# A change to a kernel

A Trainium2 kernel in raw Bass. Each change is traced through the code before it is run; then its result is given, and at the end why.

## The inputs

From the reference program:

~~~python
kernel_name = 'mk_xattn_ffn_d2_seqx_r8_e82ec3'
~~~

The reference program's inputs, by name, type and shape:

~~~text
x: float32 [32, 128, 128]
ctx_1024: float32 [32, 128, 128]
mask_BxS2_bf1: bool [32, 128]
L0_xattn_Wq: float32 [128, 128]
L0_xattn_bq: float32 [128]
L0_xattn_Wk: float32 [128, 128]
L0_xattn_bk: float32 [128]
L0_xattn_Wv: float32 [128, 128]
L0_xattn_bv: float32 [128]
L0_xattn_Wo: float32 [128, 128]
L0_xattn_bo: float32 [128]
L0_ffn_waff: float32 [8, 128]
L0_ffn_W1: float32 [8, 128, 512]
L0_ffn_b1: float32 [8, 512]
L0_ffn_W2: float32 [8, 512, 128]
L0_ffn_b2: float32 [8, 128]
L0_ffn_affinity_threshold: float32 []
L1_xattn_ln1_s: float32 [128]
L1_xattn_ln1_b: float32 [128]
L1_xattn_lnc_s: float32 [128]
L1_xattn_lnc_b: float32 [128]
L1_xattn_Wq: float32 [128, 1024]
L1_xattn_Wkv: float32 [128, 2048]
L1_xattn_null_kv: float32 [2, 64]
L1_xattn_Wo: float32 [1024, 128]
L1_xattn_lno_s: float32 [128]
L1_xattn_lno_b: float32 [128]
L1_ffn_w_gate: float32 [512, 128]
L1_ffn_w_up: float32 [512, 128]
L1_ffn_w_down: float32 [128, 512]
~~~

## The kernel

This version passes the check below. Parts that the changes do not touch are left out, as marked.

~~~python
from contextlib import ExitStack
import concourse.bass as bass
from concourse import mybir
ALU = mybir.AluOpType
ACT = mybir.ActivationFunctionType
BF16 = mybir.dt.bfloat16
F32 = mybir.dt.float32
I32 = mybir.dt.int32
U32 = mybir.dt.uint32
AX_X = mybir.AxisListType.X
P = 128
EPS_BLOCK = 1e-5
EPS_L1 = 1e-6
def wait(eng, sem, value):
    if isinstance(value, int) and value <= 0:
        return
    eng.wait_ge(sem, value)
# ... lines 18 to 27 left out
def routing_state(nc, space, ctx):
    B, E, G = 32, 8, 8
    def sb(name, shape, dt=F32):
        return space.enter_context(nc.sbuf_tensor("r_" + name, shape, dt))
# ... lines 32 to 47 left out
def attention_routing_block(nc, ctx, space, consts, x, ctxT, w, wr, x_res, xn2, stats2, psum, dram):
    B, S, D = x.shape
    H = 16
    HD = D // H
    Q4 = 4
    E = 8
# ... lines 54 to 65 left out
    def sb(name, shape, dt=F32):
        return space.enter_context(nc.sbuf_tensor(name, shape, dt))
# ... lines 68 to 71 left out
    wq, wk, wv, wo = (sb(f"l0_w{n}", [P, D]) for n in "qkvo")
    bq, bk = sb("l0_bq", [P, 1]), sb("l0_bk", [P, 1])
    bv, bo_row = sb("l0_bv", [P, 1]), sb("l0_bo", [P, D])
# ... lines 75 to 79 left out
    xb = sb("l0_xb", [P, 2, D])
    xn = sb("l0_xn", [P, 2, D])
# ... lines 82 to 89 left out
    on = sb("l0_on", [P, D])
# ... lines 91 to 116 left out
    def sync_part(sp, after_first_loads):
        def load_x(i):
            a, z = LOADS[i]
            sp.dma_start(x_res[:, a:z, :], x[a:z].rearrange("b p d -> p b d")).then_inc(xc_ld[i] if i else x0_ld, 16)
# ... lines 121 to 131 left out
    def scalar_loads(act):
        act.dma_start(wk[:], w["Wk"]).then_inc(w_in, 16)
        act.dma_start(wq[:], w["Wq"]).then_inc(w_in, 16)
# ... lines 135 to 151 left out
    def pool_part(g, after_setup, before_loop):
# ... lines 153 to 158 left out
        def x_norm(b, s):
# ... lines 160 to 162 left out
            nc.gpsimd.tensor_scalar(xn[:, s, :], x_res[:, b, :], mv[:, s, 0:1], rs[:, s, 1:2],
                                    ALU.subtract, ALU.mult).then_inc(xn_ready, 1)
        def x_plus(b, s):
# ... lines 166 to 169 left out
            nc.gpsimd.tensor_tensor(xb[:, s, :], x_res[:, b, :], bo_row[:], ALU.add).then_inc(xb_ready, 1)
# ... lines 171 to 185 left out
        def route_norm(r):
# ... lines 187 to 194 left out
            nc.gpsimd.tensor_scalar(xn2[:, r, :], x_res[:, r, :], stats2[:, r, 0:1], rt["rs2"][:, r:r + 1],
                                    ALU.subtract, ALU.mult).then_inc(rsem["xn2"], 1)
        def denominators(q):
# ... lines 198 to 202 left out
            nc.gpsimd.tensor_scalar(spread, stats2[:, cols, 1], float(D), None, ALU.mult).then_inc(den_seq, 1)
# ... lines 204 to 259 left out
    def tensor_part(pe, expert_sums_part):
# ... lines 261 to 281 left out
        def projections(b, s):
# ... lines 283 to 291 left out
            q = nc.tensor.matmul(qp[:, 2 * S:3 * S], wq[:], xT[:, s, :], start=True, stop=True)
# ... lines 293 to 376 left out
        def o_transpose(b, s):
            pe.wait_ge(on_ready, 2 * b + 2)
            nc.tensor.transpose(yp[:, 0:S], on[:], ident[:]).then_inc(outp_done, 1)
# ... lines 380 to 447 left out
    def scalar_part(act, after_exps):
# ... lines 449 to 453 left out
        def x_copy(b, s):
# ... lines 455 to 457 left out
            nc.scalar.copy(xT[:, s, :], first_x(b)).then_inc(xT_ready, 1)
        def route_copy(r):
            act.wait_ge(rsem["xnt"], r + 1)
            wait(act, rsem["num_done"], r - 1)
            nc.scalar.copy(rt["xnT"][:, r % 2, :], xnp[r >= LATE]).then_inc(rsem["xnT"], 1)
        def k_copy(b, s):
# ... lines 464 to 467 left out
            nc.scalar.activation(kT[:, b % 3, :], (first_k[b] if b < 2 else xp)[:, S:2 * S], ACT.Identity, bias=bk[:], scale=1.0).then_inc(kT_ready, 1)
        def v_copy(b, s):
# ... lines 470 to 473 left out
            nc.scalar.copy(v[:, b % 4, :, 0:HD], (first_v[b] if b < 2 else xp)[:, 3 * S:4 * S].rearrange("p (h d) -> p h d", h=H)).then_inc(v_ready, 1)
        def exps(b, s, k):
            act.wait_ge(t_done, 4 * b + k + 1)
            wait(act, pv_done, 4 * b + k - 3)
            nc.scalar.activation(pT[:, k, :], tp[k], ACT.Exp, scale=SCALE).then_inc(exp_ready, 1)
        def pv_copy(b, s):
            act.wait_ge(pv_done, 4 * b + 4)
            wait(act, outp_done, 3 * (b - 2) + 1)
            nc.scalar.copy(oev[:, s, :], yp).then_inc(oev_ready, 1)
        def o_copy(b, s):
            act.wait_ge(outp_done, 3 * b + 2)
            wait(act, outp_done, 3 * b)
            nc.scalar.copy(oT[:], yp[:, 0:S]).then_inc(oT_ready, 1)
        act.wait_ge(cst, consts["n_ready"])
        nc.scalar.activation(rt["ones"][:], ident[:], ACT.Identity, bias=1.0, scale=0.0).then_inc(rsem["wsq"], 1)
# ... lines 489 to 522 left out
    def vector_part(dve):
        def x_stats(b, s):
            x_loaded(dve, b)
            nc.vector.bn_stats(bn[:, s, :], x_res[:, b, :]).then_inc(mv_done, 1)
# ... lines 527 to 529 left out
        def x_norm(b, s):
            dve.wait_ge(rs_done, 2 * b + 2)
            nc.vector.tensor_scalar(xn[:, s, :], x_res[:, b, :], mv[:, s, 0:1], rs[:, s, 1:2],
                                    ALU.subtract, ALU.mult).then_inc(xn_ready, 1)
# ... lines 534 to 547 left out
        def choose_reciprocal(q):
# ... lines 549 to 551 left out
            nc.vector.reciprocal(rt["tmp"][:, 0:n, :], rt["den"][:, q % 2, 0:n, :]).then_inc(seq, 1)
        def choose_affinity(q):
# ... lines 554 to 560 left out
            nc.vector.tensor_reduce(rt["mval"][:, cols], aff, AX_X, ALU.max).then_inc(seq, 1)
# ... lines 562 to 570 left out
        def choose_expert(q):
# ... lines 572 to 575 left out
            nc.vector.tensor_reduce(smax, score, AX_X, ALU.max).then_inc(seq, 1)
            dve.wait_ge(seq, first + 6)
            nc.vector.tensor_tensor(rt["tcrb"][:, cols, :], score, smax.unsqueeze(2).broadcast_to(shape), ALU.is_equal).then_inc(seq, 1)
        def choose_seen(q):
# ... lines 580 to 584 left out
            nc.vector.tensor_reduce(rt["gsum"][:], tcr.rearrange("p b e -> p e b"), AX_X, ALU.add).then_inc(seq, 1)
# ... lines 586 to 613 left out
        def locate_position(q):
# ... lines 615 to 617 left out
            nc.vector.tensor_reduce(rt["posf"][:, cols], rt["place"][:, 0:n, :], AX_X, ALU.add).then_inc(seq, 1)
# ... lines 619 to 623 left out
        def maxima(b, s, k):
# ... lines 625 to 627 left out
            nc.vector.tensor_reduce(mx[:, s, Q4 * k:Q4 * k + Q4], maxp[k % 2].rearrange("p (h t) -> p h t", h=Q4),
                                    AX_X, ALU.max).then_inc(mx_ready, 1)
        def normalise(b, s):
            dve.wait_ge(outp_done, 3 * b + 1)
            o3 = yp.rearrange("p (h c) -> p h c", h=H)
            nc.vector.reciprocal(rden[:], o3[:, :, HD]).then_inc(on_ready, 1)
            dve.wait_ge(on_ready, 2 * b + 1)
            wait(dve, outp_done, 3 * (b - 1) + 2)
            nc.vector.tensor_tensor(on[:].rearrange("p (h d) -> p h d", h=H), o3[:, :, 0:HD],
                                    rden[:].unsqueeze(2).broadcast_to([P, H, HD]), ALU.mult).then_inc(on_ready, 1)
        def residual(b, s):
            dve.wait_ge(outp_done, 3 * b + 3)
            dve.wait_ge(xb_ready, b + 1)
            nc.vector.tensor_tensor(x_res[:, b, :], yp[:, S:2 * S], xb[:, s, :], ALU.add).then_inc(x1_stats, 1)
        def residual_stats(b, s):
            dve.wait_ge(x1_stats, 3 * b + 1)
            nc.vector.bn_stats(bn2[:, s, :], x_res[:, b, :]).then_inc(x1_stats, 1)
            dve.wait_ge(x1_stats, 3 * b + 2)
            nc.vector.bn_aggr(stats2[:, b, :], bn2[:, s, :]).then_inc(x1_stats, 1)
        def route_scale(r):
            dve.wait_ge(rsem["rs2"], 2 * r + 2)
            dve.wait_ge(rsem["xn2"], r)
            nc.vector.tensor_scalar(xn2[:, r, :], x_res[:, r, :], stats2[:, r, 0:1], rt["rs2"][:, r:r + 1],
                                    ALU.subtract, ALU.mult).then_inc(rsem["xn2"], 1)
# ... lines 652 to 718 left out
    def sb(name, shape, dt=F32):
        return ctx.enter_context(nc.sbuf_tensor(name, shape, dt))
# ... lines 721 to 754 left out
def expert_block(nc, ctx, space, consts, w, psum, dram, route, l0, pos_g):
    B, D = 32, P
    E, F = 8, 512
    FC = F // P
# ... lines 759 to 766 left out
    def sb(name, shape, dt=F32):
        return space.enter_context(nc.sbuf_tensor("e_" + name, shape, dt))
# ... lines 769 to 772 left out
    W1, W2 = sb("w1", [P, E, F + FC]), sb("w2", [P, E * FC, D])
    w1t, w2t = sb("w1t", [P, WT, F + FC]), sb("w2t", [P, WT, F])
    b1_col = sb("b1_col", [P, E * FC])
    gb1 = sb("gb1", [P, E * FC])
    b2_row = sb("b2_row", [P, E, D])
    Dc, Cc, CD = sb("Dc", [P, E, D]), sb("Cc", [P, D]), sb("CD", [P, E, D])
# ... lines 779 to 795 left out
    xt, xtT = sb("xt", [P, XT, D]), sb("xtT", [P, 2, D])
    hT = sb("hT", [P, 2, F])
    yt = sb("yt", [P, YT, D])
# ... lines 799 to 880 left out
    def tensor_part(pe, layer1_setup):
# ... lines 882 to 898 left out
        def down(i):
# ... lines 900 to 905 left out
            for c in range(FC):
                last = nc.tensor.matmul(psum[:, 5 + s, 0:D], hT[:, s, c * P:(c + 1) * P],
                                        w2t[:, i % WT, c * D:(c + 1) * D],
# ... lines 909 to 947 left out
    def scalar_part(act, layer1_setup):
        def x_copy(i):
            act.wait_ge(xtt_done, i + 1)
            wait(act, h_done, i - 1)
            nc.scalar.copy(xtT[:, i % 2, :], xtp[:, 0:P]).then_inc(xtT_done, 1)
# ... lines 953 to 955 left out
        def gelu(i):
# ... lines 957 to 959 left out
            for c in range(FC):
                last = nc.scalar.activation(hT[:, s, c * P:(c + 1) * P], psum[:, 1 + s, c * P:(c + 1) * P], ACT.Gelu,
                                            bias=w1t[:, slot, F + c:F + c + 1], scale=1.0)
# ... lines 963 to 965 left out
        for i in range(NT):
# ... lines 967 to 969 left out
            if i == 4:
                act.wait_ge(from_dve, LOGIT)
                nc.scalar.activation(red[:, 2:3], red[:, 1:2], ACT.Tanh, scale=0.5).then_inc(from_act, 1)
            q, stage = rank_step(i)
            if stage == 0:
                act.wait_ge(rank_pe, 2 * q + 1)
                nc.scalar.copy(tT[:], chosenT).then_inc(tT_ready, 1)
# ... lines 977 to 984 left out
    def vector_part(dve, layer1_setup):
# ... lines 986 to 988 left out
        def floor(dst, src, whole, above):
# ... lines 990 to 992 left out
            seq.then(nc.vector.tensor_tensor(dst, dst, above, ALU.subtract))
# ... lines 994 to 997 left out
        seq.then(nc.vector.tensor_reduce(last_tile[:], sums[:], AX_X, ALU.add))
        seq.then(nc.vector.tensor_tensor(cmp[:], last_tile[0:1, 0:E - 1].unsqueeze(1).broadcast_to([1, NT, E - 1]),
                                             tile_no[:, 0:NT].unsqueeze(2).broadcast_to([1, NT, E - 1]), ALU.is_le))
        nc.vector.tensor_reduce(eidf[:], cmp[:], AX_X, ALU.add)
        seq.then(nc.vector.tensor_tensor(jump[:], cmp[:], skip[0:1, 0:E - 1].unsqueeze(1).broadcast_to([1, NT, E - 1]), ALU.mult))
        nc.vector.tensor_copy(eid[:], eidf[:])
        seq.then(nc.vector.tensor_reduce(tauf[:], jump[:], AX_X, ALU.add))
# ... lines 1005 to 1012 left out
        seq.then(nc.vector.tensor_reduce(Cc[:], b2_row[:].rearrange("p e d -> p d e"), AX_X, ALU.add))
        nc.vector.tensor_tensor(CD[:], Cc[:].unsqueeze(1).broadcast_to([P, E, D]), Dc[:], ALU.subtract).then_inc(from_dve, 1)
        layer1_setup.vector(dve)
        def y_out_copy(i):
# ... lines 1017 to 1022 left out
            nc.vector.tensor_tensor(yt[:, i % YT, :], psum[:, 5 + i % 2, 0:D], at(CD, e), ALU.add).then_inc(yt_done, 1)
# ... lines 1024 to 1028 left out
        def sorted_rows():
            seq.then(nc.vector.tensor_tensor(shift[:], last_tile[:], nt[:], ALU.subtract))
            seq.then(nc.vector.tensor_scalar(shift[:], shift[:], float(P), float(-ZERO_ROW), ALU.mult, ALU.add))
            seq.then(nc.vector.tensor_tensor(shift[:], shift[:], rt["region"][:], ALU.subtract))
            seq.then(nc.vector.tensor_tensor(rt["num"][:], rt["tcr"][:], shift[:].unsqueeze(1).broadcast_to([P, B, E]), ALU.mult))
            seq.then(nc.vector.tensor_reduce(posz[:], rt["num"][:], AX_X, ALU.add))
            seq.then(nc.vector.tensor_tensor(posz[:], posz[:], rt["posf"][:], ALU.add))
        by_group = rt["aff"][:].rearrange("p (g b) e -> p g (b e)", b=G)
        def affinity_part(k):
            value = rest[:] if k else by_group
            seq.then(nc.vector.tensor_copy(parts[:, :, k, :], value))
            if k < 2:
                seq.then(nc.vector.tensor_tensor(rest[:], value, parts[:, :, k, :], ALU.subtract))
# ... lines 1042 to 1049 left out
        def own_distance(q):
            dve.wait_ge(rank_pe, 2 * q + 2)
            nc.vector.tensor_tensor(dd[:], rank.rearrange("p (b t) -> p b t", b=G),
                                    rt["mval"][:, G * q:G * q + G].unsqueeze(2).broadcast_to([P, G, P]), ALU.subtract).then_inc(cnt_seq, 1)
# ... lines 1054 to 1057 left out
        def count_before(q):
# ... lines 1059 to 1062 left out
            nc.vector.tensor_reduce(cnt[:, q, :], ee[:], AX_X, ALU.add).then_inc(cnt_seq, 1)
# ... lines 1064 to 1070 left out
        for i in range(NT):
            y_out_copy(i)
            if i == 1:
                nc.vector.tensor_reduce(red[:, 0:1], rt["aff"][:].rearrange("p b e -> p (b e)"), AX_X, ALU.add).then_inc(from_dve, 1)
            if i == 3:
                dve.wait_ge(from_pe, ASUM)
                nc.vector.scalar_tensor_tensor(out=red[:, 1:2], in0=rank[:, 0:1], scalar=1.0 / (B * P * E), in1=thr[:],
                                               op0=ALU.mult, op1=ALU.subtract).then_inc(from_dve, 1)
# ... lines 1079 to 1120 left out
def attention_ffn_block(nc, ctx, consts, w, wff, early, x_res, psum, before, gathered, out):
    B, S, D, F = 32, P, P, 512
    FC = F // P
    H, HD = 16, 64
    NP = H // 2
    Q4 = 4
    SCALE = float(H) ** -0.5
    G = P // H
    M = 1.5 * 2.0 ** 23
    FLOOR = 1e-5
    def sb(name, shape, dt=F32):
        return ctx.enter_context(nc.sbuf_tensor("a_" + name, shape, dt))
    def fb(name, shape, dt=F32):
        return ctx.enter_context(nc.sbuf_tensor("f_" + name, shape, dt))
    def sem(name):
        return ctx.enter_context(nc.semaphore("a_" + name))
    def fsem(name):
        return ctx.enter_context(nc.semaphore("f_" + name))
    negI, ident, identb, minus_half = consts["negI"], consts["ident"], consts["identb"], consts["minus_half"]
    Wq, Wk, Wo = early["Wq"], early["Wk"], early["Wo"]
    Wv = sb("Wv", [P, H * HD])
    nk_row, nv_row, nv_col = sb("nk_row", [P, HD]), sb("nv_row", [P, HD]), sb("nv_col", [P, 1])
    lift, lift_col, null_out = sb("lift", [P, 1]), sb("lift_col", [P, 1]), sb("null_out", [P, D])
    null_rows = sb("null_rows", [P, 2, 2, Q4, G])
    s1, b1, sc_, bc = sb("s1", [P, 1]), sb("b1", [P, 1]), sb("sc", [P, 1]), sb("bc", [P, 1])
    so_row, bo_row = sb("so_row", [P, D]), sb("bo_row", [P, D])
    mask8, mask_col = sb("mask8", [P, B], mybir.dt.uint8), sb("mask_col", [P, B])
    mrow8, mask_row = sb("mrow8", [P, B, S], mybir.dt.uint8), sb("mask_row", [P, B, S], BF16)
    cin = sb("cin", [P, 2, D])
    wf = fb("wf", [P, 3, F])
    bn = sb("bn", [P, 2, 2, 6])
    mv = sb("mv", [P, 2, 2, 2])
    rs, rt = sb("rs", [P, 2, 2]), sb("rt", [P, 2, 2])
    xn, cn = sb("xn", [P, 2, D]), sb("cn", [P, 2, D])
    xT, cT, cTm = sb("xT", [P, 2, S]), sb("cT", [P, S]), sb("cTm", [P, 2, S])
    qT, kT = sb("qT", [P, 2, NP, S]), sb("kT", [P, 2, NP, S])
    v = sb("v", [P, 2, H, HD])
    mask_sel = sb("mask_sel", [P, 2, Q4, Q4 * G])
    mxf, mxT = sb("mxf", [P, H]), sb("mxT", [P, 2, S], BF16)
    mx, sel = early["mx"], early["sel"]
    pT = sb("pT", [P, 4, Q4 * S])
    pnT, rT = sb("pnT", [P, S]), sb("rT", [P, S])
    r_all = sb("r_all", [P, 2, Q4 * S])
# ... lines 1164 to 1170 stand in the diff
    wsum, wmean, wrec, wk = (early[n] for n in ("wsum", "wmean", "wrec", "wk"))
    big_m = fb("big_m", [P, 1])
    vpe, rs3 = fb("vpe", [P, 1]), fb("rs3", [P, 2])
    fxn, am, amc, rc = fb("xn", [P, D]), fb("am", [P, 1]), fb("amc", [P, 2]), fb("rc", [P, 1])
# ... lines 1175 to 1182 stand in the diff
    cin_ld = [sem(f"cin_ld{s}") for s in range(2)]
    x2_ready, x2_stats = sem("x2_ready"), sem("x2_stats")
    pool_rs, rs_ready, xcn_ready = sem("pool_rs"), sem("rs_ready"), sem("xcn_ready")
    tr_done, xT_ready, cT_ready = sem("tr_done"), sem("xT_ready"), sem("cT_ready")
    xqt_done = sem("xqt_done")
    hq_in = sem("hq_in")
    cTm_ready, sel_ready = sem("cTm_ready"), sem("sel_ready")
    q_done, qT_ready, k_done, kT_ready = sem("q_done"), sem("qT_ready"), sem("k_done"), [sem(f"kT_ready{half}") for half in range(2)]
    v_done, v_ready = sem("v_done"), sem("v_ready")
    max_done, mxf_ready, mx_ready = sem("max_done"), sem("mxf_ready"), sem("mx_ready")
    row_done, row_ready = sem("row_done"), sem("row_ready")
    t_done, exp_ready, pn_ready = sem("t_done"), sem("exp_ready"), sem("pn_ready")
    pv_done, sums_done, inverse_seq = (sem(n) for n in ("pv_done", "sums_done", "inverse_seq"))
    r_stored, r_spread = sem("r_stored"), [sem(f"r_spread{half}") for half in range(2)]
    oT_ready, out_done, o_stats = sem("oT_ready"), sem("out_done"), sem("o_stats")
    rso_ready = sem("rso_ready")
    xb_ready, x3_stats = sem("xb_ready"), sem("x3_stats")
    f_in, wsum_done, wsum_all, w_seq = (fsem(n) for n in ("w_in", "wsum_done", "wsum_all", "w_seq"))
    rs3_ready, fx_seq, amc_ready, sg_ready, xq_ready = (
        fsem(n) for n in ("rs3_ready", "x_seq", "amc_ready", "sg_ready", "xq_ready"))
    xqT_ready, gate_done, up_done, th_ready, gt_ready = (fsem(n) for n in ("xqT_ready", "gate_done", "up_done", "th_ready", "gt_ready"))
    h_ready, h_seq, hr_ready, hd_ready, ht_ready, hq_ready = (
        fsem(n) for n in ("h_ready", "h_seq", "hr_ready", "hd_ready", "ht_ready", "hq_ready"))
    htr_done, hqT_ready, down_done, x4_ready = fsem("htr_done"), fsem("hqT_ready"), fsem("down_done"), fsem("x4_ready")
    stored = [fsem(f"stored{s}") for s in range(2)]
    N_W = 15 * 16
    maxp = [psum[:, i, :] for i in (0, 1)]
    tp = [psum[:, i, :] for i in (2, 3)]
    op = [psum[:, i, :] for i in (4, 5)]
    pa, pb = psum[:, 6, :], psum[:, 7, :]
    LAST = B - 3
    gate_bank = {LAST: tp[0], LAST + 1: maxp[1], LAST + 2: tp[0]}
    up_bank = {LAST: tp[1], LAST + 1: maxp[0], LAST + 2: tp[1]}
    xq_bank = {LAST + 1: op[0], LAST + 2: op[1]}
    gate_of, up_of = [[t.get(f, u) for f in range(B)] for t, u in ((gate_bank, pb), (up_bank, pa))]
    xtp = [xq_bank.get(f, pb)[:, 3 * S:4 * S].bitcast(BF16)[:, 0:S] for f in range(B)]
    xcp = [pa if b < 2 else maxp[1] for b in range(B)]
    H_LAST = LAST - 1
    down_of = [pa if f == LAST + 2 else pb for f in range(B)]
    htp = [t.bitcast(BF16)[:, 0:F] for t in down_of]
    r_bank = maxp[1], maxp[0]
# ... lines 1224 to 1227 left out
    setup_out = op[1][:, 0:D]
# ... lines 1229 to 1247 left out
    def sync_weights(sp):
# ... lines 1249 to 1251 left out
        sp.dma_start(so_row[:], w["lno_s"].partition_broadcast(P)).then_inc(w_in, 16)
# ... lines 1253 to 1263 left out
    def sync_part(sp):
# ... lines 1265 to 1283 left out
        def turn_h(f):
            sp.wait_ge(hq_ready, f + 1)
            wait(sp, down_done, f)
            sp.dma_start_transpose(hqT[:].rearrange("p (c q) -> p c q", c=FC), hq[:]).then_inc(hq_in, 16)
# ... lines 1288 to 1297 left out
                store(b - 5)
        for f in range(B - 5, B):
            store(f)
        for s in range(2):
            sp.wait_ge(stored[s], 16 * (B // 2))
    def pool_setup(g):
        nc.gpsimd.memset(mx[:], 0.0).then_inc(p_set, 1)
    def pool_part(g):
        def gather(b):
            if b >= 2:
                g.wait_ge(y_in[b % 2], 16 * (b // 2))
            nc.gpsimd.indirect_dma_start(
                out=y[:, b, :], out_offset=None, in_=gather_src,
                in_offset=bass.IndirectOffsetOnAxis(ap=pos_g[:, b:b + 1].bitcast(U32), axis=0)).then_inc(y_in[b % 2], 16)
        def residual(b):
            slot_wait(g, y_in, b)
            nc.gpsimd.tensor_tensor(x_res[:, b, :], x_res[:, b, :], y[:, b, :], ALU.add).then_inc(x2_ready, 1)
        def spread_of_x(b):
            nc.gpsimd.tensor_scalar(rt[:, b % 2, 0:1], mv[:, b % 2, 0, 1:2], 1.0 + EPS_L1, EPS_BLOCK * EPS_L1,
                                    ALU.mult, ALU.add).then_inc(pool_rs, 1)
        def spread_of_context(b):
            nc.gpsimd.tensor_scalar_add(rt[:, b % 2, 1:2], mv[:, b % 2, 1, 1:2], EPS_L1).then_inc(pool_rs, 1)
        def first_rsqrt(b):
            g.wait_ge(x2_stats, 6 + 2 * b)
            spread_of_x(b)
            g.wait_ge(pool_rs, 4 + b)
            nc.gpsimd.tensor_tensor(rs[:, b, 0:1], rt[:, b, 0:1], minus_half[:, 0:1], ALU.pow).then_inc(rs_ready, 1)
        def rsqrt(b):
            s = b % 2
            g.wait_ge(x2_stats, 4 * b + 4)
            wait(g, xcn_ready, b - 1)
            spread_of_x(b)
            spread_of_context(b)
            g.wait_ge(pool_rs, 2 * b + 3)
            nc.gpsimd.tensor_tensor(rs[:, s, :], rt[:, s, :], minus_half[:, 0:2], ALU.pow).then_inc(rs_ready, 1)
        def mask_columns(b):
            wait(g, sums_done, b - 1)
            nc.gpsimd.tensor_copy(mask_sel[:, b % 2, :, :].rearrange("p i m -> p (i m)")[:, ::(Q4 + 1) * G],
                                  mask_col[:, b:b + 1].broadcast_to([P, Q4])).then_inc(sel_ready, 1)
        def mask_context(b):
            g.wait_ge(cT_ready, b + 1)
            wait(g, v_done, 2 * (b - 1))
# ... lines 1340 to 1355 stand in the diff
        def hidden_scales(f):
            s = slice(f % 2, f % 2 + 1)
            g.wait_ge(amc_ready, f + 1)
            if f == 0:
                g.wait_ge(w_seq, 4)
            wait(g, h_ready, f - 1)
            nc.gpsimd.tensor_tensor(sgh[:, s], amc[:, s], wk[:, 0:1], ALU.mult).then_inc(sg_ready, 1)
            nc.gpsimd.tensor_scalar(cc[:, s], amc[:, s], amc[:, s], wk[:, 1:2], ALU.mult, ALU.mult).then_inc(sg_ready, 1)
        def hidden_round(f):
            g.wait_ge(ht_ready, f + 1)
            if f >= 1:
                wait_hq_taken(g, f - 1)
            nc.gpsimd.tensor_scalar(hq[:], ht[:], -M, 127.0, ALU.add, ALU.min).then_inc(hq_ready, 1)
        def out_scale(f):
            s = slice(f % 2, f % 2 + 1)
            g.wait_ge(hr_ready, f + 1)
            wait(g, x4_ready, f - 1)
            nc.gpsimd.tensor_tensor(hd[:, s], hmc[:, s], wmean[:, 2:3], ALU.mult).then_inc(hd_ready, 1)
        g.wait_ge(setup_done, 4)
        g.wait_ge(*before[0])
        nc.gpsimd.memset(mask_sel[:], 0.0).then_inc(p_set, 1)
        nc.gpsimd.memset(big_m[:], M).then_inc(p_set, 1)
        g.wait_ge(p_set, 2)
        mask_columns(0)
        for q in gathered["ready"]:
            g.wait_ge(*q)
        gather(0)
        gather(1)
        residual(0)
        first_rsqrt(0)
        residual(1)
        gather(2)
        first_rsqrt(1)
        gather(3)
        residual(2)
        for b in range(B):
            if b >= 2:
                x_plus(b - 2)
                out_rsqrt(b - 2)
            if 1 <= b and b + 1 < B:
                mask_context(b + 1)
            if b + 1 < B:
# ... lines 1398 to 1426 left out
    class Setup:
        def prepare(self, dve):
            dve.wait_ge(w_in, N_W)
            nc.vector.tensor_tensor(lift[:], bc[:], sc_[:], ALU.subtract).then_inc(lift_seq, 1)
            dve.wait_ge(lift_seq, 1)
            nc.vector.tensor_scalar(lift_col[:], lift[:], 1.0 / D, None, ALU.mult).then_inc(lift_seq, 1)
# ... lines 1433 to 1467 left out
        def null_shift(self, dve, which):
# ... lines 1469 to 1471 left out
            nc.vector.scalar_tensor_tensor(out=weight, in0=null[:].unsqueeze(1).broadcast_to([P, H, HD]), scalar=-1.0 / D, in1=weight,
# ... lines 1473 to 1494 left out
        def context_norms(self, dve):
            dve.wait_ge(pool_rs, 3)
            for b in range(2):
                nc.vector.tensor_scalar(cn[:, b, :], cin[:, b, :], mv[:, b, 1, 0:1], rs[:, b, 1:2],
                                        ALU.subtract, ALU.mult).then_inc(wsum_done, 1)
# ... lines 1500 to 1505 left out
        def context_copy(self, act, b):
# ... lines 1507 to 1512 left out
            nc.scalar.activation(cT[:], setup_bank[:, b * S:(b + 1) * S], ACT.Identity, bias=1.0, scale=1.0).then_inc(cT_ready, 1)
# ... lines 1514 to 1516 left out
        def weight_magnitudes(self, dve):
            dve.wait_ge(f_in, 3 * 16)
            for i in range(3):
                last = nc.vector.tensor_reduce(wsum[:, i:i + 1], wf[:, i, :], AX_X, ALU.add, apply_absolute_value=True)
# ... lines 1521 to 1523 left out
        def weight_means(self, dve):
            dve.wait_ge(wsum_all, 2)
            dve.wait_ge(cT_ready, 1)
            nc.vector.tensor_scalar(wmean[:, 0:3], setup_bank[:, 2 * S:2 * S + 3], 1.0 / (D * F), FLOOR, ALU.mult, ALU.max).then_inc(w_seq, 1)
            dve.wait_ge(w_seq, 1)
            nc.vector.reciprocal(wrec[:, 0:3], wmean[:, 0:3]).then_inc(w_seq, 1)
# ... lines 1530 to 1532 left out
    def tensor_part(pe):
# ... lines 1534 to 1552 left out
        def queries(b, half):
            bank = (pa, pb)[half]
            if half == 0:
# ... lines 1556 to 1561 left out
                elif b >= 3:
                    pe.wait_ge(o_stats, 3 * (b - 3) + 1)
# ... lines 1564 to 1583 left out
        def output(b):
            if b >= B - 2:
                pe.wait_ge(oT_ready, 2 * b + 2)
            if b == B - 1:
                pe.wait_ge(o_stats, 3 * (b - 1) + 1)
# ... lines 1589 to 1594 left out
            for p in range(NP):
                last = nc.tensor.matmul(pa[:, 0:D], oT[:, p, :], Wo[:, p, :], start=(p == 0), stop=(p == NP - 1))
            last.then_inc(out_done, 1)
        def values(b, half):
# ... lines 1599 to 1612 left out
            else:
                pe.wait_ge(o_stats, 3 * (b - 2) + 1)
# ... lines 1615 to 1698 left out
        def gate_part(f):
            if f == 0:
                pe.wait_ge(w_seq, 11)
            if f >= LAST - 1:
                pe.wait_ge(xqT_ready, f + 1)
            if f < LAST:
                pe.wait_ge(v_ready, 2 * (f + 3) + 1)
            elif f == LAST:
                pe.wait_ge(exp_ready, 4 * B - 1)
            elif f == LAST + 1:
                pe.wait_ge(row_ready, 2 * B + 1)
            else:
                pe.wait_ge(gt_ready, LAST + 1)
            nc.tensor.matmul(gate_of[f], xqT[:], wq[:, 0, :], start=True, stop=True).then_inc(gate_done, 1)
        def up_part(f):
            if f < LAST:
                pe.wait_ge(v_ready, 2 * (f + 3) + 2)
            elif f == LAST:
                pe.wait_ge(exp_ready, 4 * B)
            elif f == LAST + 1:
                pe.wait_ge(row_ready, 2 * B + 2)
            else:
                pe.wait_ge(h_ready, LAST + 1)
            nc.tensor.matmul(up_of[f], xqT[:], wq[:, 1, :], start=True, stop=True).then_inc(up_done, 1)
        def h_transposes(f):
            pe.wait_ge(hq_ready, f + 1)
            if f == LAST - 1:
                pe.wait_ge(xqT_ready, LAST + 1)
            if f == LAST + 2:
                pe.wait_ge(o_stats, 3 * (B - 1) + 1)
            elif f >= LAST:
                pe.wait_ge(x4_ready, f)
            for c in range(FC):
                last = nc.tensor.transpose(htp[f][:, c * S:(c + 1) * S], hq[:, c * P:(c + 1) * P], identb[:])
            last.then_inc(htr_done, 1)
        def down(f):
            if f < H_LAST:
                pe.wait_ge(hq_in, 16 * (f + 1))
                if f < H_LAST - 1:
                    pe.wait_ge(xqT_ready, f + 3)
                else:
                    pe.wait_ge(gt_ready, f + 2)
# ... lines 1741 to 1747 stand in the diff
            keys(b, 0)
            keys(b, 1)
        for b in range(2):
            values(b, 0)
            values(b, 1)
        transposes(0)
        queries(0, 0)
        queries(0, 1)
        max_scores(0, 0)
        maxima_transpose(0, 0)
        for b in range(B):
            more = b + 1 < B
            f = b - 3 if b >= 3 else None
            if b == 0:
                transposes(1)
            max_scores(b, 1)
            scores(b, 0)
            minus_max(b, 0)
            if b >= 5:
                down(b - 5)
            if more:
                queries(b + 1, 0)
            maxima_transpose(b, 1)
            if b >= 2:
                values(b, 0)
            if b >= 1 and more:
                keys(b + 1, 0)
            if f is not None:
                gate_part(f)
            minus_max(b, 1)
            scores(b, 1)
            if more:
                max_scores(b + 1, 0)
            if b >= 2:
                values(b, 1)
            if more:
                queries(b + 1, 1)
            if f is not None:
                up_part(f)
            if not more:
                down(b - 4)
# ... lines 1789 to 1822 left out
    def scalar_part(act):
        act.wait_ge(w_in, N_W)
        act.wait_ge(setup_done, 4)
        def xc_copy(b):
            act.wait_ge(tr_done, b + 1)
            wait(act, q_done, 2 * (b - 1))
            nc.scalar.activation(xT[:, b % 2, :], xcp[b][:, 0:S], ACT.Identity, bias=b1[:], scale=s1[:]).then_inc(xT_ready, 1)
            if b >= 2:
                wait(act, cTm_ready, b)
                nc.scalar.activation(cT[:], xcp[b][:, S:2 * S], ACT.Identity, bias=1.0, scale=1.0).then_inc(cT_ready, 1)
        def xq_copy(f):
            act.wait_ge(xqt_done, f + 1)
            wait(act, up_done, f)
            nc.scalar.copy(xqT[:], xtp[f]).then_inc(xqT_ready, 1)
        def exps(b, half):
            act.wait_ge(t_done, 2 * b + half + 1)
            for e in range(2):
                if half == 0:
                    wait(act, sums_done, b)
                else:
                    wait(act, pv_done, 2 * b)
                nc.scalar.activation(pT[:, 2 * half + e, :], tp[e], ACT.Exp, scale=SCALE).then_inc(exp_ready, 1)
        def maxima_copy(b, half):
            act.wait_ge(row_done, 2 * b + half + 1)
            nc.scalar.copy(mxT[:, half, :], (pb, maxp[1])[half][:, 2 * S:3 * S]).then_inc(row_ready, 1)
        def reciprocal_copy(half):
            act.wait_ge(row_done, 2 * B + half + 1)
            if half == 0:
                act.wait_ge(oT_ready, 2 * (B - 1))
            nc.scalar.copy(r_all[:, half, :], r_bank[half]).then_inc(row_ready, 1)
        def null_exp(b):
            act.wait_ge(row_ready, 2 * b + 2)
            wait(act, sums_done, b)
            nc.scalar.activation(pnT[:], mxT[:, 1, :], ACT.Exp, scale=SCALE).then_inc(pn_ready, 1)
        def k_copy(b):
            act.wait_ge(k_done, 2 * b + 2)
            wait(act, t_done, 2 * (b - 1))
            nc.scalar.copy(kT[:, b % 2, 4:8, :].rearrange("p n k -> p (n k)"), key_bank(b, 1)).then_inc(kT_ready[1], 1)
        def q_copy(b, half):
            act.wait_ge(q_done, 2 * b + half + 1)
            wait(act, t_done, 2 * (b - 1))
            nc.scalar.copy(qT[:, b % 2, 4 * half:4 * half + 4, :].rearrange("p n q -> p (n q)"), (pa, pb)[half]).then_inc(qT_ready, 1)
        def v_copy(b, half):
            act.wait_ge(v_done, 2 * b + half + 1)
            wait(act, pv_done, 2 * (b - 1))
            nc.scalar.copy(v[:, b % 2, 8 * half:8 * half + 8, :].rearrange("p h d -> p (h d)"), value_bank(b, half)).then_inc(v_ready, 1)
        def gate_tanh(f):
            act.wait_ge(gate_done, f + 1)
            act.wait_ge(sg_ready, 2 * f + 2)
            wait(act, gt_ready, f)
            nc.scalar.activation(th[:], gate_of[f], ACT.Tanh, scale=sgh[:, f % 2:f % 2 + 1]).then_inc(th_ready, 1)
        def h_scale(f):
            act.wait_ge(hr_ready, f + 1)
# ... lines 1876 to 1886 stand in the diff
        xc_copy(0)
        q_copy(0, 0)
        q_copy(0, 1)
        maxima_copy(0, 0)
        for b in range(B):
            more = b + 1 < B
            f = b - 3 if b >= 3 else None
            if b == 0:
                xc_copy(1)
            exps(b, 0)
            if more:
                q_copy(b + 1, 0)
            maxima_copy(b, 1)
            if b >= 2:
                v_copy(b, 0)
            if f is not None:
                gate_tanh(f)
            null_exp(b)
            exps(b, 1)
            if b >= 2:
                v_copy(b, 1)
            if more:
                q_copy(b + 1, 1)
            if f is not None:
                h_scale(f)
            if b >= 1 and more:
                k_copy(b + 1)
            if b + 2 < B:
                xc_copy(b + 2)
            if not more:
                break
            maxima_copy(b + 1, 0)
            if b >= 2:
                xq_copy(b - 2)
        f = LAST
        xq_copy(f)
        reciprocal_copy(0)
        reciprocal_copy(1)
        h_copy(f - 1)
        gate_tanh(f)
        xq_copy(f + 1)
# ... lines 1928 to 1936 left out
    def vector_part(dve):
        def stats(b):
# ... lines 1939 to 1942 left out
            nc.vector.bn_stats(bn[:, s, 0, :], x_res[:, b, :]).then_inc(x2_stats, 1)
# ... lines 1944 to 1947 left out
        def first_stats(b):
            dve.wait_ge(x2_ready, b + 1)
            nc.vector.bn_stats(bn[:, b, 0, :], x_res[:, b, :]).then_inc(x2_stats, 1)
            dve.wait_ge(x2_stats, 5 + 2 * b)
            nc.vector.bn_aggr(mv[:, b, 0, :], bn[:, b, 0, :]).then_inc(x2_stats, 1)
        def first_norm(b):
            dve.wait_ge(x2_stats, 6 + 2 * b)
            dve.wait_ge(rs_ready, b + 1)
            nc.vector.tensor_scalar(xn[:, b, :], x_res[:, b, :], mv[:, b, 0, 0:1], rs[:, b, 0:1], ALU.subtract, ALU.mult).then_inc(xcn_ready, 1)
        def norm(b):
            s = b % 2
            dve.wait_ge(x2_stats, 4 * b + 4)
            dve.wait_ge(rs_ready, b + 1)
            dve.wait_ge(tr_done, b - 1)
            nc.vector.tensor_scalar(xn[:, s, :], x_res[:, b, :], mv[:, s, 0, 0:1], rs[:, s, 0:1], ALU.subtract, ALU.mult)
            nc.vector.tensor_scalar(cn[:, s, :], cin[:, s, :], mv[:, s, 1, 0:1], rs[:, s, 1:2],
                                    ALU.subtract, ALU.mult).then_inc(xcn_ready, 1)
        def k_copy(b, half):
            dve.wait_ge(k_done, 2 * b + half + 1)
            wait(dve, t_done, 2 * (b - 1))
            nc.vector.tensor_copy(kT[:, b % 2, 4 * half:4 * half + 4, :].rearrange("p n k -> p (n k)"), key_bank(b, half)).then_inc(kT_ready[half], 1)
        def maxima(b, half):
            dve.wait_ge(max_done, 2 * b + half + 1)
            nc.vector.tensor_reduce(mxf[:, 8 * half:8 * half + 8].rearrange("p (e h) -> p e h", e=2),
                                    psum[:, 0:2, :].rearrange("p e (h t) -> p e h t", h=Q4), AX_X, ALU.max).then_inc(mxf_ready, 2)
            dve.wait_ge(mxf_ready, 2 * (2 * b + half + 1))
            if half == 0:
                wait(dve, t_done, 2 * (b - 1))
            nc.vector.tensor_scalar(mx[:, b % 2, :, 32 * half:32 * half + Q4], mxf[:, 8 * half:8 * half + 8].rearrange("p (e i) -> p e i", e=2),
                                    0.0, None, ALU.max).then_inc(mx_ready, 1)
        def inverse(b):
            dve.wait_ge(sums_done, b + 1)
            if b >= 1:
                dve.wait_ge(r_stored, 16 * b)
            nc.vector.reciprocal(rT[:], denP).then_inc(inverse_seq, 1)
        def normalise(b, half):
            dve.wait_ge(pv_done, 2 * b + half + 1)
            if b == B - 1:
                dve.wait_ge(row_ready, 2 * B + half + 1)
            else:
                dve.wait_ge(r_spread[half], 32 * (b + 1))
            wait(dve, out_done, b)
            nc.vector.tensor_tensor(oT[:, 4 * half:4 * half + 4, :].rearrange("p n q -> p (n q)"), op[half], r_all[:, half, :],
# ... lines 1991 to 2013 stand in the diff
            n = 4 + 2 * i
            dve.wait_ge(w_seq, n)
            nc.vector.tensor_scalar(wt[:], wf[:, i, :], wrec[:, i:i + 1], M, ALU.mult, ALU.add).then_inc(w_seq, 1)
            dve.wait_ge(w_seq, n + 1)
            nc.vector.tensor_scalar(wf[:, i, :], wt[:], -M, -1.0, ALU.add, ALU.max).then_inc(w_seq, 1)
            dve.wait_ge(w_seq, n + 2)
            ins = nc.vector.tensor_scalar(wq[:, i, :], wf[:, i, :], 1.0, None, ALU.min)
            if i == 2:
                ins.then_inc(w_seq, 1)
        def quantise_x(f):
            s, n = slice(f % 2, f % 2 + 1), 4 * f
            dve.wait_ge(rs3_ready, 2 * f + 2)
            nc.vector.tensor_scalar(fxn[:], x_res[:, f, :], ag3[:, f % 2, 0:1], rs3[:, s], ALU.subtract, ALU.mult).then_inc(fx_seq, 1)
            dve.wait_ge(fx_seq, n + 1)
            nc.vector.tensor_reduce(am[:], fxn[:], AX_X, ALU.max, apply_absolute_value=True).then_inc(fx_seq, 1)
            dve.wait_ge(fx_seq, n + 2)
            wait(dve, sg_ready, 2 * (f - 1))
            nc.vector.tensor_scalar(amc[:, s], am[:], FLOOR, 1.0 / 127.0, ALU.max, ALU.mult).then_inc(amc_ready, 1)
            dve.wait_ge(amc_ready, f + 1)
            nc.vector.reciprocal(rc[:], amc[:, s]).then_inc(fx_seq, 1)
            dve.wait_ge(fx_seq, n + 3)
            nc.vector.tensor_scalar(xt[:], fxn[:], rc[:], M, ALU.mult, ALU.add).then_inc(fx_seq, 1)
            dve.wait_ge(fx_seq, n + 4)
            wait(dve, xqT_ready, f)
            nc.vector.tensor_scalar(xq[:], xt[:], -M, 127.0, ALU.add, ALU.min).then_inc(xq_ready, 1)
        def gate_multiply(f):
            dve.wait_ge(th_ready, f + 1)
            wait(dve, h_ready, f)
            nc.vector.scalar_tensor_tensor(out=gt[:], in0=th[:], scalar=1.0, in1=gate_of[f], op0=ALU.add, op1=ALU.mult).then_inc(gt_ready, 1)
        def multiply(f):
# ... lines 2044 to 2061 stand in the diff
            nc.vector.tensor_scalar(hq[:], ht[:], -M, 127.0, ALU.add, ALU.min).then_inc(hq_ready, 1)
        def finish(f):
            dve.wait_ge(down_done, f + 1)
            dve.wait_ge(hd_ready, f + 1)
            if f >= 2:
                dve.wait_ge(stored[f % 2], 16 * (f // 2))
            nc.vector.scalar_tensor_tensor(out=x4[:, f % 2, :], in0=down_of[f][:, 0:D], scalar=hd[:, f % 2:f % 2 + 1],
                                           in1=x_res[:, f, :], op0=ALU.mult, op1=ALU.add).then_inc(x4_ready, 1)
        for b in range(2):
            k_copy(b, 0)
            k_copy(b, 1)
        first_stats(0)
        first_norm(0)
        first_stats(1)
        first_norm(1)
        maxima(0, 0)
        for b in range(B):
            more = b + 1 < B
            f = b - 3 if b >= 3 else None
            if b >= 2:
                out_copy(b - 2)
            maxima(b, 1)
            if b >= 5:
                finish(b - 5)
            if b + 2 < B:
                stats(b + 2)
            if b >= 2:
                out_norm(b - 2)
            if b >= 1 and more:
                k_copy(b + 1, 0)
            if f is not None:
                gate_multiply(f)
            if b + 2 < B:
                norm(b + 2)
            if b >= 1:
                normalise(b - 1, 0)
                normalise(b - 1, 1)
            if more:
                maxima(b + 1, 0)
            if f is not None:
                multiply(f)
                h_range(f)
# ... lines 2104 to 2136 left out
def two_layers(nc, d, out):
    B = 32
# ... lines 2139 to 2141 left out
    with ExitStack() as ctx:
        def sb(name, shape, dt=F32):
            return ctx.enter_context(nc.sbuf_tensor(name, shape, dt))
        x_res = sb("x_res", [P, B, P])
# ... lines 2146 to 2154 left out
        with ExitStack() as layer0:
            l0 = attention_routing_block(nc, ctx, layer0, consts, d["x"], d["ctxT"],
                                         {n: d["L0_" + n] for n in ("Wq", "Wk", "Wv", "Wo", "bq", "bk", "bv", "bo")},
                                         dict(waffT=d["E_waffT"]), x_res, xy, stats2, psum, dram)
# ... lines 2159 to 2163 left out
        af = attention_ffn_block(nc, ctx, consts,
                                 {n[2:]: t for n, t in d.items() if n.startswith("A_")} | dict(ctx=d["ctx"]),
                                 {n: d["F_" + n] for n in ("gateT", "upT", "downT")}, early,
                                 x_res, psum, ex["done"],
# ... lines 2168 to 2201 left out
def kernel(x, ctx_1024, mask_BxS2_bf1, L0_xattn_Wq, L0_xattn_bq, L0_xattn_Wk, L0_xattn_bk, L0_xattn_Wv, L0_xattn_bv,
# ... lines 2203 to 2213 left out
    B, S, D = x.shape
    E, F = L0_ffn_b1.shape
# ... lines 2216 to 2218 left out
    wq, wkv, null_kv = plain(L1_xattn_Wq)[:, columns], plain(L1_xattn_Wkv), plain(L1_xattn_null_kv)
    arrays = dict(
# ... lines 2221 to 2223 left out
        E_W1b=np.concatenate([plain(L0_ffn_W1), T(plain(L0_ffn_b1).reshape(E, F // P, P))], axis=2),
        E_W2=plain(L0_ffn_W2), E_b2=plain(L0_ffn_b2),
        E_b1T=T(plain(L0_ffn_b1).reshape(E * F // P, P)), E_waffT=T(L0_ffn_waff),
        E_thr=plain(L0_ffn_affinity_threshold).reshape(1),
        E_tile_no=np.arange(B + E, dtype=np.float32).reshape(1, B + E),
        A_Wq=plain(wq), A_Wk=plain(wkv[:, :inner][:, columns]), A_Wv=plain(wkv[:, inner:]), A_Wo=plain(L1_xattn_Wo)[columns],
# ... lines 2230 to 2237 left out
    out = nc.dram_tensor("out", (B, S, D), F32, kind="ExternalOutput").ap()
# ... lines 2239 to 2241 left out
~~~

## The check

Each version is built for the chip and then run in the instruction-level simulator with its race detector on. The run must end, and the outputs must be finite and agree with the reference within bounds. A version can fail by a data race, a semaphore race, a deadlock, NaN or inf, wrong values, a read of memory that it has not written, or a refusal by the build. The simulator fills memory that was never written with NaN and refuses most reads of bytes that still belong to an earlier tile.

## Change 1, to the kernel above

~~~diff
--- before.py
+++ after.py
@@ -1164,7 +1164,7 @@
     oT = sb("oT", [P, NP, S])
     o = sb("o", [P, D])
     bno, mvo, rso = sb("bno", [P, 6]), sb("mvo", [P, 2]), sb("rso", [P, 2])
-    on, on2 = sb("on", [P, D]), sb("on2", [P, D])
+    on = sb("on", [P, D])
     xb = sb("xb", [P, D])
     bn3, ag3 = sb("bn3", [P, 6]), sb("ag3", [P, 2, 2])
     wt, wq = fb("wt", [P, F]), fb("wq", [P, 3, F], BF16)
@@ -1175,8 +1175,10 @@
     sgh, cc = fb("sgh", [P, 2]), fb("cc", [P, 2])
     xt, xq, xqT = fb("xt", [P, D]), fb("xq", [P, D], BF16), fb("xqT", [P, S], BF16)
     th, gt, h = fb("th", [P, F]), fb("gt", [P, F]), fb("h", [P, F])
-    hm, hmc, hr, hd = fb("hm", [P, 1]), fb("hmc", [P, 2]), fb("hr", [P, 1]), fb("hd", [P, 2])
+    hm, hmc, hr, hd = fb("hm", [P, 1]), fb("hmc", [P, 2]), fb("hr", [P, 2]), fb("hd", [P, 2])
     ht, hq, hqT = fb("ht", [P, F]), fb("hq", [P, F], BF16), fb("hqT", [P, F], BF16)
+    h_of = [h] * (B - 1) + [fb("h_end", [P, F])]
+    hqT_of = [hqT] * (B - 1) + [fb("hqT_end", [P, F], BF16)]
     x4 = fb("x4", [P, 2, D])
     w_in, p_set, setup_done = sem("w_in"), sem("p_set"), sem("setup_done")
     sa_done = sem("sa_done")
@@ -1340,16 +1342,16 @@
             nc.gpsimd.tensor_tensor(cTm[:, b % 2, :], cT[:], mask_row[:, b, :], ALU.mult).then_inc(cTm_ready, 1)
         def out_rsqrt(b):
             g.wait_ge(o_stats, 3 * b + 3)
-            wait(g, x3_stats, 5 * (b - 1) + 1)
+            wait(g, x3_stats, 4 * (b - 1) + 2)
             nc.gpsimd.tensor_scalar_add(rso[:, 0:1], mvo[:, 1:2], EPS_L1).then_inc(rso_ready, 1)
             g.wait_ge(rso_ready, 2 * b + 1)
             nc.gpsimd.tensor_tensor(rso[:, 1:2], rso[:, 0:1], minus_half[:, 0:1], ALU.pow).then_inc(rso_ready, 1)
         def x_plus(b):
             g.wait_ge(x2_ready, b + 1)
-            wait(g, x3_stats, 5 * (b - 1) + 3)
+            wait(g, x3_stats, 4 * (b - 1) + 2)
             nc.gpsimd.tensor_tensor(xb[:], x_res[:, b, :], bo_row[:], ALU.add).then_inc(xb_ready, 1)
         def block_rsqrt(f):
-            g.wait_ge(x3_stats, 5 * f + 5)
+            g.wait_ge(x3_stats, 4 * f + 4)
             nc.gpsimd.tensor_scalar_add(vpe[:], ag3[:, f % 2, 1:2], EPS_BLOCK).then_inc(rs3_ready, 1)
             g.wait_ge(rs3_ready, 2 * f + 1)
             nc.gpsimd.tensor_tensor(rs3[:, f % 2:f % 2 + 1], vpe[:], minus_half[:, 0:1], ALU.pow).then_inc(rs3_ready, 1)
@@ -1741,7 +1743,7 @@
             else:
                 pe.wait_ge(hqT_ready, f - H_LAST + 1)
             for c in range(FC):
-                last = nc.tensor.matmul(down_of[f][:, 0:D], hqT[:, c * S:(c + 1) * S], wq[:, 2, c * D:(c + 1) * D],
+                last = nc.tensor.matmul(down_of[f][:, 0:D], hqT_of[f][:, c * S:(c + 1) * S], wq[:, 2, c * D:(c + 1) * D],
                                         start=(c == 0), stop=(c == FC - 1))
             last.then_inc(down_done, 1)
         for b in range(2):
@@ -1876,11 +1878,12 @@
             if f == 0:
                 act.wait_ge(p_set, 3)
             wait(act, hq_ready, f)
-            nc.scalar.activation(ht[:], h[:], ACT.Identity, scale=hr[:], bias=big_m[:]).then_inc(ht_ready, 1)
+            nc.scalar.activation(ht[:], h_of[f][:], ACT.Identity, scale=hr[:, f % 2:f % 2 + 1], bias=big_m[:]).then_inc(ht_ready, 1)
         def h_copy(f):
             act.wait_ge(htr_done, f - H_LAST + 1)
-            wait(act, down_done, f)
-            nc.scalar.copy(hqT[:], htp[f]).then_inc(hqT_ready, 1)
+            if f < B - 1:
+                wait(act, down_done, f)
+            nc.scalar.copy(hqT_of[f][:], htp[f]).then_inc(hqT_ready, 1)
         for b in range(2):
             v_copy(b, 0)
             v_copy(b, 1)
@@ -1991,23 +1994,22 @@
                                     ALU.mult).then_inc(oT_ready, 1)
         def out_copy(b):
             dve.wait_ge(out_done, b + 1)
-            wait(dve, x3_stats, 5 * (b - 1) + 1)
+            wait(dve, x3_stats, 4 * (b - 1) + 1)
             nc.vector.tensor_tensor(o[:], pa[:, 0:D], null_out[:], ALU.add).then_inc(o_stats, 1)
             dve.wait_ge(o_stats, 3 * b + 1)
             nc.vector.bn_stats(bno[:], o[:]).then_inc(o_stats, 1)
             dve.wait_ge(o_stats, 3 * b + 2)
             nc.vector.bn_aggr(mvo[:], bno[:]).then_inc(o_stats, 1)
         def out_norm(b):
+            dve.wait_ge(o_stats, 3 * b + 3)
+            nc.vector.scalar_tensor_tensor(out=on[:], in0=o[:], scalar=mvo[:, 0:1], in1=so_row[:], op0=ALU.subtract, op1=ALU.mult).then_inc(x3_stats, 1)
+            dve.wait_ge(x3_stats, 4 * b + 1)
             dve.wait_ge(rso_ready, 2 * b + 2)
-            nc.vector.tensor_scalar(on[:], o[:], mvo[:, 0:1], rso[:, 1:2], ALU.subtract, ALU.mult).then_inc(x3_stats, 1)
-            dve.wait_ge(x3_stats, 5 * b + 1)
-            nc.vector.tensor_tensor(on2[:], on[:], so_row[:], ALU.mult).then_inc(x3_stats, 1)
-            dve.wait_ge(x3_stats, 5 * b + 2)
             dve.wait_ge(xb_ready, b + 1)
-            nc.vector.tensor_tensor(x_res[:, b, :], on2[:], xb[:], ALU.add).then_inc(x3_stats, 1)
-            dve.wait_ge(x3_stats, 5 * b + 3)
+            nc.vector.scalar_tensor_tensor(out=x_res[:, b, :], in0=on[:], scalar=rso[:, 1:2], in1=xb[:], op0=ALU.mult, op1=ALU.add).then_inc(x3_stats, 1)
+            dve.wait_ge(x3_stats, 4 * b + 2)
             nc.vector.bn_stats(bn3[:], x_res[:, b, :]).then_inc(x3_stats, 1)
-            dve.wait_ge(x3_stats, 5 * b + 4)
+            dve.wait_ge(x3_stats, 4 * b + 3)
             wait(dve, xq_ready, b - 1)
             nc.vector.bn_aggr(ag3[:, b % 2, :], bn3[:]).then_inc(x3_stats, 1)
         def weight_signs(i):
@@ -2044,18 +2046,19 @@
             dve.wait_ge(up_done, f + 1)
             dve.wait_ge(gt_ready, f + 1)
             dve.wait_ge(sg_ready, 2 * f + 2)
-            wait(dve, ht_ready, f)
-            nc.vector.scalar_tensor_tensor(out=h[:], in0=up_of[f], scalar=cc[:, f % 2:f % 2 + 1], in1=gt[:],
+            if f < B - 1:
+                wait(dve, ht_ready, f)
+            nc.vector.scalar_tensor_tensor(out=h_of[f][:], in0=up_of[f], scalar=cc[:, f % 2:f % 2 + 1], in1=gt[:],
                                            op0=ALU.mult, op1=ALU.mult).then_inc(h_ready, 1)
         def h_range(f):
             s, n = slice(f % 2, f % 2 + 1), 2 * f
             dve.wait_ge(h_ready, f + 1)
-            nc.vector.tensor_reduce(hm[:], h[:], AX_X, ALU.max, apply_absolute_value=True).then_inc(h_seq, 1)
+            nc.vector.tensor_reduce(hm[:], h_of[f][:], AX_X, ALU.max, apply_absolute_value=True).then_inc(h_seq, 1)
             dve.wait_ge(h_seq, n + 1)
             wait(dve, hd_ready, f - 1)
             nc.vector.tensor_scalar(hmc[:, s], hm[:], FLOOR, 1.0 / 127.0, ALU.max, ALU.mult).then_inc(h_seq, 1)
             dve.wait_ge(h_seq, n + 2)
-            nc.vector.reciprocal(hr[:], hmc[:, s]).then_inc(hr_ready, 1)
+            nc.vector.reciprocal(hr[:, s], hmc[:, s]).then_inc(hr_ready, 1)
         def h_round(f):
             dve.wait_ge(ht_ready, f + 1)
             wait_hq_taken(dve, f - 1)
~~~

### Trace

1. The hunks, in diff order.
 - `on2` is removed and `on` stays [P, D].
 - `hr` goes from [P, 1] to [P, 2]. New `h_end` (f32, 2048 bytes) and `hqT_end` (bf16, 1024 bytes) are reached through `h_of`, `hqT_of`.
 - Pool `out_rsqrt`, `x_plus`, `block_rsqrt`: `x3_stats` thresholds are recast from 5 to 4 per trip.
 - PE `down` reads `hqT_of[f]`.
 - ACT `h_scale` reads `h_of[f]` and `hr[:, f%2]`. `h_copy` writes `hqT_of[f]`, with the `down_done` wait dropped at f=31.
 - DVE `out_copy` has a new threshold. `out_norm` is two `scalar_tensor_tensor` instead of three ops, with waits moved.
 - DVE `multiply` writes `h_of[f]` and drops its `ht_ready` wait at f=31. `h_range` reads `h_of[f]` and writes `hr[:, s]`.

2. Count of `x3_stats`. `out_norm(b)` now increments for `on`, `x_res`, `bn3`, `ag3`, giving 4b+1, 4b+2, 4b+3, 4b+4. For b=0 that is 1,2,3,4; for b=15 it is 61..64; for b=31 it is 125..128. Inner waits are 4b+1 before `x_res`, 4b+2 before `bn_stats`, 4b+3 before `bn_aggr`. Each names the increment just before it. All printed increments come from DVE, a strict FIFO by the Trainium skill's tensor engine page, so no other increment can meet a wait. The count closes.

3. Who frees `o` and `mvo`? `out_copy(b)` waits 4(b-1)+1, the first op of trip b-1, which is the last reader of `o` and of `mvo[:, 0:1]`. For b=0 the value is -3 and is skipped; for b=1 it is 1; for b=31 it is 121. Pool also reads `mvo[:, 1:2]` in `out_rsqrt(b-1)`, signalled at `rso_ready` 2(b-1)+1. Does DVE still see that before `bn_aggr` rewrites `mvo`? The wait on `rso_ready` was moved below the first op but not removed: `dve.wait_ge(rso_ready, 2 * b + 2)` in trip b-1 precedes `out_copy(b)` on the queue. That closes it.

4. Does the first op have its operands, now that it no longer waits for `rso_ready`? It reads `o` (`o_stats` 3b+1) and `mvo` (3b+3). The new `dve.wait_ge(o_stats, 3 * b + 3)` covers both: b=0 waits 3, b=31 waits 96. The VectorE page warns that a same-engine `[P,1]` statistic is read stale without a semaphore; here the semaphore is present. `so_row` comes by DMA under `w_in`, and `prepare` has DVE wait `N_W`; the old second op read the same row. The counting lines of `w_in` are partly left out, but the readers' position after `prepare` is unaltered.

5. The write of `on`: its last reader is the `x_res` op of trip b-1. Trip b-1 waits 4(b-1)+2 before its `bn_stats`, so DVE has passed that read. The second op reads `on` after 4b+1, `rso[:, 1:2]` after `rso_ready` 2b+2, and `xb` after `xb_ready` b+1. It writes `x_res[:, b, :]`, which `x_plus(b)` reads on Pool; `xb_ready` b+1 is completion of that read. Closed.

6. Buffers rewritten by Pool. `rso` is last read by the second DVE op, number 4(b-1)+2 of trip b-1. `wait(g, x3_stats, 4 * (b - 1) + 2)` says exactly that; a threshold of +1 would by itself name only the first op, and the scale moved to the second op. `xb` has the same reader and threshold. b=0 gives -2, skipped; b=1 gives 2; b=31 gives 122. `block_rsqrt(f)` reads `ag3` at 4f+4, its `bn_aggr`. Each closes.

7. `bn3` and `ag3`. `bn3` in trip b is written after DVE waited 4b+1 and 4b+2, which imply aggregation 4b of the previous trip. `ag3[:, b % 2]` was last read by `quantise_x(b-2)` and, on Pool, `block_rsqrt(b-2)`. `wait(dve, xq_ready, b - 1)` stands, and that xq follows `rs3_ready` 2(b-2)+2. Closed.

8. Arithmetic: old `((o-m)*rs)*so + xb`, new `((o-m)*so)*rs + xb`. Same product in fp32, rounding aside. Operands are all SBUF at partition 0, pointer scalars are [P, 1], so neither the quadrant hang nor the two-PSUM-input rule applies.

9. Could the moved waits form a cycle? DVE at trip b runs `out_copy(b-2)`, later `out_norm(b-2)`. Pool runs `x_plus(b-2)`, `out_rsqrt(b-2)`, wanting `x3_stats` from `out_norm(b-3)`, one trip earlier on DVE, and `o_stats` from `out_copy(b-2)`. For b=2 only `o_stats` 3 is wanted. For b=17, Pool wants 4·14+2=58, from `out_norm(14)` at b=16. No cycle.

10. `hr` with two columns. Writer is the reciprocal in `h_range(f)`; reader is `h_scale(f)`, after `hr_ready` f+1. Column f%2 was last read by `h_scale(f-2)`, done at `ht_ready` f-1. For f=2, `multiply(2)` waits `ht_ready` 2, more than the 1 needed. For f=15 it waits 15, needed 14. For f=31 the wait is dropped; the column is 1, last read by `h_scale(29)`, done at 30. `multiply(30)` waited `ht_ready` 30. Exactly enough. With the old single column this would have raced `h_scale(30)`.

11. `h_end`. len(`h_of`)=31+1=32, so index 31 is the new tensor. `multiply(31)` writes it; `h_range(31)` reads it after `h_ready` 32; `h_scale(31)` reads it after `hr_ready` 32, which follows. `h` itself may still be read by `h_scale(30)`, and nobody rewrites it. Did the dropped wait order anything else? `hm` is guarded by `h_seq` 2(f-1)+2=62, `hmc` by `hd_ready` 30, `gt` by `gt_ready`, and `ht` by ACT's own `hq_ready` 31. `h_round` carries its own `ht_ready` wait. `up_of[31]`=`tp[1]` is read after `up_done` 32. Closed.

12. `hqT_end`. `H_LAST`=28, so `h_copy` runs for f=28..31 and gives `hqT_ready` 1..4. `down(31)` waits 31-28+1=4, then reads `hqT_end`: written before read. Without `down_done` 31, may `h_copy(31)` overlap `down(30)`? `down(30)` reads `hqT` and writes `pb`; `h_copy(31)` reads `htp[31]`, a view of `pa`, and writes `hqT_end`. Different banks and buffers. `down(31)` writes `pa` only after `hqT_ready` 4, hence after the ACT read. `h_copy(30)` keeps `down_done` 30 before overwriting `hqT`. The DMA in `turn_h` writes `hqT` for trips whose `down` reads index below 31, so the names match.

13. `pa` before the last transposes: `h_transposes(31)` waits `o_stats` 3·31+1=94, the DVE read of `pa` in `out_copy(31)`, unchanged. `h_copy(31)` waits `htr_done` 4. No bank pairing is unguarded.

14. Space: net growth is 2048+1024+4-512 bytes, about 2.5 KiB before padding. The full total cannot be formed with declarations left out. The tails of the DVE, ACT and PE programs are also left out, so any further use of `x3_stats`, `hr` or `h` there cannot be checked; no printed line conflicts.

15. Weighing: no fault found. The riskiest new access is the reciprocal into `hr[:, 1]` at f=31 without its own `ht_ready` wait, closed by `wait(dve, ht_ready, f)` in `multiply(30)`. Next is `h_copy(31)` beside `down(30)`, closed by the separate buffer and bank. The forecast is a pass, with remaining risk in unseen tail lines and total space.

Verdict before the run: it passes the check (chance of passing: 92 in 100).

### Result

The version passed the check. It also gave the right result on a Trainium2 chip.

## Why change 1 passed

A near version failed with a data race:

~~~text
RaceCondition: Single-core race (core 0)
WRITE(f_hr) without proper synchronization with prior op READ(f_hr) which is Activation instruction #1129, but this WRITE is only synchronized with Activation instructions through #1127.
Prior Instruction I-15799 : ACT Activation wait:S[f_hq_ready]>=30 out=[dt.float32@f_ht_set:[[512, 128], [1, 512]]] in=[dt.float32@f_h_set:[[512, 128], [1, 512]], dt.float32@f_big_m_set:[[1, 128], [1, 1]], dt.float32@f_hr_set:[[1, 128], [1, 1]], 0] func=ActivationFunctionType.Identity  update:S[f_ht_ready]++1
[cut]
~~~

From that version to this one:

~~~diff
--- before.py
+++ after.py
@@ -1176,5 +1176,5 @@
     xt, xq, xqT = fb("xt", [P, D]), fb("xq", [P, D], BF16), fb("xqT", [P, S], BF16)
     th, gt, h = fb("th", [P, F]), fb("gt", [P, F]), fb("h", [P, F])
-    hm, hmc, hr, hd = fb("hm", [P, 1]), fb("hmc", [P, 2]), fb("hr", [P, 1]), fb("hd", [P, 2])
+    hm, hmc, hr, hd = fb("hm", [P, 1]), fb("hmc", [P, 2]), fb("hr", [P, 2]), fb("hd", [P, 2])
     ht, hq, hqT = fb("ht", [P, F]), fb("hq", [P, F], BF16), fb("hqT", [P, F], BF16)
     h_of = [h] * (B - 1) + [fb("h_end", [P, F])]
@@ -1879,5 +1879,5 @@
                 act.wait_ge(p_set, 3)
             wait(act, hq_ready, f)
-            nc.scalar.activation(ht[:], h_of[f][:], ACT.Identity, scale=hr[:], bias=big_m[:]).then_inc(ht_ready, 1)
+            nc.scalar.activation(ht[:], h_of[f][:], ACT.Identity, scale=hr[:, f % 2:f % 2 + 1], bias=big_m[:]).then_inc(ht_ready, 1)
         def h_copy(f):
             act.wait_ge(htr_done, f - H_LAST + 1)
@@ -2059,5 +2059,5 @@
             nc.vector.tensor_scalar(hmc[:, s], hm[:], FLOOR, 1.0 / 127.0, ALU.max, ALU.mult).then_inc(h_seq, 1)
             dve.wait_ge(h_seq, n + 2)
-            nc.vector.reciprocal(hr[:], hmc[:, s]).then_inc(hr_ready, 1)
+            nc.vector.reciprocal(hr[:, s], hmc[:, s]).then_inc(hr_ready, 1)
         def h_round(f):
             dve.wait_ge(ht_ready, f + 1)
~~~

The easiest place to break is the last trip. `multiply(31)` no longer waits on `ht_ready`, because it writes `h_end` instead of `h`. That wait also ordered the later `reciprocal` into `hr` behind `h_scale(f-1)` on ACT.

The near version shows the loss. Its `hr` had one column, and the message names a WRITE of `f_hr` against an ACT READ. That read is I-15799, which waits `f_hq_ready` >= 30, reads `f_h_set` and `f_hr_set`, and is therefore `h_scale(30)`. The write is not printed as an instruction. It is likely the reciprocal of `h_range(31)`, since only at f=31 is the wait gone.

Here `hr[:, s]` at f=31 is column 1 and `h_scale(30)` reads column 0. Column 1 was last read by `h_scale(29)`, complete at `ht_ready` 30. DVE already waited for 30 in `multiply(30)` through `wait(dve, ht_ready, f)`. In the kernel before the change, the same line at f=31 waited for 31 and protected the single column.

The deciding rule is from the message: a write must be synchronized with the prior read of the same bytes on another engine. The code supplies the ordering.

The trace in hindsight. Step 10 decided it: two columns, `ht_ready` 30 needed, 30 waited, and it predicted that "With the old single column this would have raced `h_scale(30)`", which the near version's message bears out. Recounted, 4·14+2=58, 4·30+2=122, 3·31+1=94 and 2048+1024+4-512=2564 bytes all hold. Step 14 left the space total open; the build settles it. Steps 4 and 12 touch left-out lines: the counting of `w_in` and the program tail that calls `h_copy` for 29 to 31. The pass shows no fault there in the simulator, and the chip result was also right.

To carry over. When a wait is dropped because one buffer got a private copy, list every other buffer that the same wait protected downstream, here the scale `hr`, and recount the last trip for each slot.
